# A change to a kernel

A Trainium2 kernel in raw Bass. Each change is traced through the code before it is run; then its result is given, and at the end why.

## The inputs

The reference program's inputs, by name, type and shape:

~~~text
x: float32 [12500, 64]
src: int32 [212500]
dst: int32 [212500]
edge_attr_64: float32 [212500, 64]
edge_weight1: float32 [212500, 1]
L0_gnn_conv1_Wl: float32 [64, 64]
L0_gnn_conv1_bl: float32 [64]
L0_gnn_conv1_Wr: float32 [64, 64]
L0_gnn_mlp_W1: float32 [64, 64]
L0_gnn_mlp_b1: float32 [64]
L0_gnn_mlp_W2: float32 [64, 64]
L0_gnn_mlp_b2: float32 [64]
L0_gnn_conv2_Wl: float32 [64, 64]
L0_gnn_conv2_bl: float32 [64]
L0_gnn_conv2_Wr: float32 [64, 64]
L1_gnn_u: float32 [16, 64]
L1_gnn_W1: float32 [128, 64]
L1_gnn_b1: float32 [64]
L1_gnn_g1: float32 [64]
L1_gnn_be1: float32 [64]
L1_gnn_W2: float32 [128, 64]
L1_gnn_b2: float32 [64]
L1_gnn_g2: float32 [64]
L1_gnn_be2: float32 [64]
L2_gnn_weight: float32 [64, 64]
L2_gnn_h_bias: float32 [64]
L3_gnn_W: float32 [64, 64]
L3_gnn_b: float32 [64]
~~~

## The kernel

This version passes the check below. Parts that the changes do not touch are left out, as marked.

~~~python
import concourse.bass as bass
from concourse import mybir
from contextlib import ExitStack
P = 128
N = 12500
E = 212500
H = 64
NT = -(-N // P)
NP = NT * P
C = 13
GROUPS = -(-E // (P * C))
# ... lines 12 to 17 stand in the diff
BN = TB * P
HB = BN // 2
DITERS = NB // 2
EPS = 1e-5
D = 4
BT = P // D
BATCHES = -(-NT * BT // P)
PAIR = NT * D // 2
SPAN = 16
BESIDE = 2
FC = -(-(GROUPS * C * P + P) // P // 4) * 4
# ... lines 29 to 40 left out
def gnn_program(nc, x_rows, x_feat, src_idx, dst_idx, src_flat, dst_flat, att, edge_feat, consts, valid, weights,
# ... lines 42 to 45 left out
    V, S, T = nc.vector, nc.scalar, nc.tensor
    ctx = ExitStack()
    with ctx:
        def sb(name, shape, dt=f32):
            return ctx.enter_context(nc.sbuf_tensor(name, shape, dt))
        def sem(name):
            return ctx.enter_context(nc.semaphore(name))
        def sems(name, n=2):
            return [sem(f"{name}{i}") for i in range(n)]
# ... lines 55 to 58 left out
        edge_h = dram("edge_h", [GROUPS, P, C * H])
# ... lines 60 to 62 left out
        feat = sb("feat", [P, NP + W])
        wide = sb("wide", [P, NP])
        rdeg = wide[0:H, :]
        att_s = wide[:, NP - GROUPS * C:NP].rearrange("p (g c) -> p g c", c=C)
        resid = sb("resid", [P, NT, H])
        hop = wide[:, 0:NT * H].rearrange("p (t f) -> p t f", f=H)
        dst_f = sb("dst_f", [P, GROUPS, C])
        idx = sb("idx", [P, RING, C], i32)
        gath = sb("gath", [P, 2, C, 2 * H])
        oneh = sb("oneh", [P, 2, C, W])
        area = sb("area", [P, 2 * BN + 2 * BN + 6 * TB * H + 2 * C * H])
        accum = area[:, 4 * BN + 6 * TB * H:].rearrange("p (s c f) -> p s c f", s=2, f=H)
        cst = sb("cst", [P, 2, P])
        ident, iota0 = cst[:, 0, :], cst[:, 1, :]
        val = sb("val", [P, NT])
        iota_w = sb("iota_w", [P, 1, W])
        group_w = sb("group_w", [P, 2, 2, C])
        ones = sb("ones", [P, P])
# ... lines 81 to 89 left out
        deg_n = sb("deg_n", [P, NT])
        dinv = sb("dinv", [P, NT])
        dinv2 = sb("dinv2", [P, NT])
        bn = sb("bn", [P, 4, H])
        bnz = sb("bnz", [H, 4])
        stats = sb("stats", [H, 2 * NB, 6])
        sta = area[:, 0:2 * BN].rearrange("p (s n) -> p s n", s=2)
        stb = area[:, 2 * BN:4 * BN].rearrange("p (s n) -> p s n", s=2)
# ... lines 98 to 103 stand in the diff
        TW = NT * P // 4
        NF = NT * H
        by_node = [t.rearrange("p (t f) -> p t f", f=H)
                   for t in (wide[:, 0:NF], wide[:, NF:2 * NF], feat[:, NP + W - NF:NP + W])]
        x_root, x_half, x_lin = by_node[0], wide[:, NF:2 * NF], by_node[2]
        y_lin, y_root, mean_x = by_node[0], by_node[2], by_node[2]
        slab = [wide[:, NF + u * TW:NF + (u + 1) * TW] for u in range(2)]
        rows1 = feat[:, 0:NT * ROWS // 2].bitcast(f16).rearrange("p (t f) -> p t f", f=ROWS)
# ... lines 112 to 117 left out
        low_oh = [flat_of(t)[:, 0:BT * P // 2].bitcast(f16).rearrange("p (g w k) -> p g w k", g=BT // BESIDE, k=BESIDE)
                  for t in (gath, oneh)]
# ... lines 120 to 142 left out
        scale = sb("scale", [P, 2, 2])
# ... lines 144 to 146 left out
        tile_in = [flat_of(t)[:, 0:TW] for t in (gath, oneh)]
# ... lines 148 to 150 left out
        banks = ctx.enter_context(nc.psum_tensor("banks", [P, 8, 512], f32))
        bank = [banks[:, i, :] for i in range(8)]
        window = [bank[7 * h][:, 0:W] for h in range(2)]
        iota_p = bank[3][:, 0:W]
        s_dst, s_par, s_att, s_xf, s_deg = sem("dst_in"), sem("params_in"), sem("att_in"), sem("xfeat_in"), sem("deg_moved")
        s_set = sem("constants_set")
        s_lim = sem("setup_steps")
        s_win = sem("windows_known")
        s_gate = sem("gate")
        s_pre = sem("pass_prepared")
        s_shift = sem("windows_shifted")
        s_pass = sem("pass_done")
        s_table = sem("table_stored")
        s_weighed = sem("onehots_placed")
        def hold(eng, s, value):
            eng.wait_ge(s, value)
            eng.sem_inc(s_gate, 1)
        class Pass:
            def __init__(self, name, gathers=True, sums=True):
# ... lines 170 to 173 left out
                self.onehot = sem(f"{name}_onehot")
                self.summed = sem(f"{name}_summed")
                self.added = sem(f"{name}_added")
        idx_in = sems("idx_in", RING)
        p_conv1, p_conv2, p_att = Pass("conv1"), Pass("conv2"), Pass("att")
        p_edge, p_msg = Pass("edge", sums=False), Pass("msg", gathers=False)
        p_hop = [Pass(f"hop{k}") for k in range(3)]
        s_ef = sems("edge_feat_in")
        s_emm = sem("edge_product")
        s_eh = sem("edge_act")
        s_esq = sem("edge_squared")
# ... lines 185 to 190 stand in the diff
        b_half, b_heads, b_res = sem("b_x_halves_in"), sem("b_lists_in"), sem("b_rows_in")
# ... lines 192 to 198 stand in the diff
        s_ok_in, s_ok = sem("counts_check_steps"), sem("counts_checked")
        h_in = [sems(f"h_slot{u}_half_in") for u in range(2)]
        h_mm, h_red, h_dve = sems("h_product", 4), sems("h_summed", 3), sems("h_steps", 3)
        s_mean_e = sem("edge_sums")
        s_bn, s_bnz, s_dg = sem("bn_steps"), sem("bnz_steps"), sem("degree_steps")
        class Turns:
            def __init__(self, name, steps, stores=True):
                self.turn, self.steps = sems(f"{name}_turn"), steps
                if stores:
                    self.stored = sems(f"{name}_stored")
            def wait(self, eng, i, h, step):
                eng.wait_ge(self.turn[h], i * self.steps + step)
                if eng is nc.scalar or eng is nc.gpsimd:
                    eng.sem_inc(s_gate, 1)
# ... lines 213 to 220 left out
        def n_windows(eng):
            eng.wait_ge(s_win, 1)
            return eng.value_load(span_i[0:1, 0:1], min_val=0, max_val=NP) // W + 1
        def group(t, g):
            return t[bass.ds(g, 1), :, :].rearrange("a p c -> (a p) c")
        def load_lists(sp, n_win, used, edge=False):
            with sp.Fori(0, n_win) as w:
                with sp.Fori(0, ITERS // 2) as j:
                    for v in range(2):
                        i = 2 * j + v
                        for h in range(2):
                            hold(sp, used, 2 * (w * ITERS + i) + h + 1)
                            sp.dma_start(idx[:, 2 * v + h, :], group(src_idx, 2 * i + h))\
                                .then_inc(idx_in[2 * v + h], 16)
                            if edge:
                                hold(sp, used, 2 * (w * ITERS + i) + h + 3)
                                sp.dma_start(eft[:, h, :], group(edge_feat, 2 * i + h)).then_inc(s_ef[h], 16)
        def gather(pool, p, n_win, windows, table, used, before):
            first = before[0] * n_win + before[1]
            with pool.Fori(0, windows) as w:
                with pool.Fori(0, ITERS // 2) as j:
                    for v in range(2):
                        for h in range(2):
                            slot = 2 * v + h
                            hold(pool, idx_in[slot], 16 * ((first + w) * (ITERS // 2) + j + 1))
                            hold(pool, used, 2 * (w * ITERS + 2 * j + v) + h + 3)
                            for c in range(C):
                                pool.indirect_dma_start(
                                    out=gath[:, h, c, 0:H], out_offset=None, in_=table[:, :],
                                    in_offset=bass.IndirectOffsetOnAxis(ap=idx[:, slot, c:c + 1], axis=0),
                                ).then_inc(p.rows_in[h], 16)
        def sum_groups(pe, p, n_win, rows_of, rows_are_in, width=H):
            pe.sem_inc(p.summed, RING)
            with pe.Fori(0, n_win) as w:
                with pe.Fori(0, ITERS // 2) as j:
                    for v in range(2):
                        i = 2 * j + v
                        for h in range(2):
                            q = 2 * (w * ITERS + i) + h
                            hold(pe, p.added, q + 1)
                            hold(pe, p.onehot, q + 1)
                            rows_are_in(pe, w * ITERS + i, h)
                            for c in range(C):
                                last = T.matmul(window[h][0:width, :], rows_of(h, c), oneh[:, h, c, :],
                                                start=(c == 0), stop=(c == C - 1))
                            last.then_inc(p.summed, 1)
        def gathered(p):
            return lambda pe, k, h: pe.wait_ge(p.rows_in[h], 16 * C * (k + 1))
        def add_windows(dve, p, n_win, before, width=H, weigh=False, scale=None):
            V.memset(feat[0:width, :], 0.0).then_inc(s_pre, 1)
            V.tensor_copy(iota_p, iota0).then_inc(s_pre, 1)
# ... lines 272 to 277 stand in the diff
                    if scale is not None:
                        scale(dve, w * ITERS + i, h)
# ... lines 280 to 288 stand in the diff
                        V.tensor_copy(group_w[:, h, 1, :], att_s[:, at, :].rearrange("p a c -> p (a c)"))\
                            .then_inc(s_weighed, 1)
                        hold(dve, s_weighed, q + 1)
                        hold(dve, p.summed, q + 3)
                        for c in range(C):
                            ins = V.tensor_scalar(oneh[:, h, c, :], iota_p, group_w[:, h, 0, c:c + 1],
                                                  group_w[:, h, 1, c:c + 1], ALU.is_equal, ALU.mult)
                    ins.then_inc(p.onehot, 1)
                def add(i, h):
                    q = 2 * (w * ITERS + i) + h
                    at = base_w[0:1, 2 * i + h:2 * i + h + 1] if isinstance(i, int) \
                        else base_w[0:1, bass.ds(2 * i + h, 1)]
                    first = dve.value_load(at, min_val=0, max_val=NP)
                    hold(dve, p.summed, q + RING + 1)
                    hold(dve, p.added, q + 2)
                    V.tensor_tensor(feat[0:width, bass.ds(first, W)], feat[0:width, bass.ds(first, W)],
                                    window[h][0:width, :], ALU.add).then_inc(p.added, 1)
                for v in range(2):
                    for h in range(2):
                        if v > 0:
                            add(v - 1, h)
                        place(v, h)
                with dve.Fori(1, ITERS // 2) as j:
                    for v in range(2):
                        for h in range(2):
                            add(2 * j + v - 1, h)
                            place(2 * j + v, h)
                for h in range(2):
                    add(ITERS - 1, h)
                hold(dve, p.added, 2 * ITERS * (w + 1) + 2)
                V.tensor_scalar(iota_p, iota_p, float(W), None, ALU.add).then_inc(s_shift, 1)
# ... lines 320 to 325 stand in the diff
                return t[lo:hi, bass.ds(b * BN, BN)]
            return t[lo:hi, bass.ds(b * BN + half * HB, HB)]
        def tiles(t, b):
            return t[:, bass.ds(b * TB, TB), :]
        def by_tile(t, b):
            return t[:, bass.ds(b * TB, TB)].rearrange("p (t o) -> p t o", o=1).to_broadcast([P, TB, H])
        def over_features(t):
            return t.rearrange("p (t o) -> p t o", o=1).to_broadcast([P, TB, H])
        def row_b(r):
            return row[:, r:r + 1, :].to_broadcast([P, TB, H])
# ... lines 336 to 341 left out
        def turns(eng, d, steps):
# ... lines 343 to 346 left out
            def run(i, parts):
                for _, h, back, step, work in sorted(parts, key=lambda part: part[:2]):
                    d.wait(eng, i - back, h, step)
                    ins = work(2 * (i - back) + h, h)
                    if ins is None:
                        eng.sem_inc(d.turn[h], 1)
# ... lines 353 to 358 left out
        def open_turns(pe, d):
            for h in range(2):
                pe.sem_inc(d.turn[h], 1)
        def store(sp, d, table):
            for h in range(2):
                sp.sem_inc(d.stored[h], 16)
            with sp.Fori(0, DITERS) as i:
                for h in range(2):
                    hold(sp, d.turn[h], (i + 1) * d.steps + 1)
                    sp.dma_start(table[bass.ds((2 * i + h) * BN, BN), :].rearrange("(t p) f -> p t f", p=P),
# ... lines 369 to 371 left out
            sp.sem_inc(s_table, 1)
        def stored(eng, d, i_block, h):
            hold(eng, d.stored[h], 16 * ((i_block - h) // 2) + 16)
        def feat_by_node(b, h):
            for t in range(TB):
                last = T.matmul(nb(h, 0)[:, t * H:(t + 1) * H], sta[0:H, h, t * P:(t + 1) * P], ident[0:H, 0:H],
                                start=True, stop=True)
            return last
        def node_by_feat(src):
            def work(b, h):
                for t in range(TB):
                    j, at = divmod(t, 4)
                    last = T.matmul(nb(h, 1 + j)[H:P, at * P:(at + 1) * P], nod[:, h, src, t, :], ident,
# ... lines 385 to 387 left out
        def take_feat(b, h):
            S.copy(sta[H:P, h, 0:4 * P], nb(h, 1)[H:P, 0:4 * P])
            return S.copy(sta[H:P, h, 4 * P:BN], nb(h, 2)[H:P, 0:3 * P])
        def times_w(w):
            def work(b, h):
                for t in range(TB):
                    last = T.matmul(nb(h, 3)[:, t * H:(t + 1) * H], sta[H:P, h, t * P:(t + 1) * P], wts[H:P, w, :],
# ... lines 395 to 397 left out
        def sums_to_sta(b, h):
            return S.copy(sta[0:H, h, :], blk(feat, 0, H, b))
        def ln_sum(b, h):
            return V.tensor_reduce(ln[:, h, 0, :], nod[:, h, 1, :, :], AX.X, ALU.add)
        def ln_center(b, h):
            return V.scalar_tensor_tensor(nod[:, h, 1, :, :], over_features(ln[:, h, 0, :]), -1.0 / H,
                                          nod[:, h, 1, :, :], ALU.mult, ALU.add)
        def ln_square(b, h):
            return S.activation(nod[:, h, 2, :, :], nod[:, h, 1, :, :], ACT.Square)
        def ln_var(b, h):
            return V.tensor_reduce(ln[:, h, 1, :], nod[:, h, 2, :, :], AX.X, ALU.add)
        def ln_std(b, h):
            return S.activation(ln[:, h, 1, :], ln[:, h, 1, :], ACT.Sqrt, bias=eps[:, :], scale=1.0 / H)
# ... lines 411 to 417 left out
        def keep_resid(b, h):
            return S.copy(tiles(resid, b), nod[:, h, 1, :, :])
# ... lines 420 to 423 left out
        def add_resid(b, h, j=0):
            return V.tensor_tensor(nod[:, h, 1, :, :], nodes(h, j), tiles(resid, b), ALU.add)
# ... lines 426 to 443 left out
        def scale_dve(dve, w, src, s):
            V.tensor_reduce(top[:, w:w + 1], src, AX.XY, ALU.max, apply_absolute_value=True).then_inc(s, 1)
            dve.wait_ge(s, 2)
            V.tensor_reduce(scale[0:1, w, 0:1], bank[7][0:1, 0:P], AX.X, ALU.max).then_inc(s, 1)
            dve.wait_ge(s, 3)
            V.tensor_scalar(scale[0:1, w, 1:2], scale[0:1, w, 0:1], 1e-30, 1.0 / TOP, ALU.max, ALU.mult).then_inc(s, 1)
            dve.wait_ge(s, 4)
            V.reciprocal(scale[0:1, w, 0:1], scale[0:1, w, 1:2]).then_inc(s, 1)
            dve.wait_ge(s, 6)
            V.tensor_copy(scale[:, w, :], bank[7][:, P:P + 2]).then_inc(s, 1)
        def scale_pe(pe, w, s):
# ... lines 455 to 457 left out
            T.matmul(bank[7][:, P:P + 2], ones[0:1, :], scale[0:1, w, :], start=True, stop=True).then_inc(s, 1)
        def high_act(act, w, to, src, s):
            act.wait_ge(s, 7)
            S.activation(to, src, ACT.Identity, scale=scale[:, w, 0:1]).then_inc(s, 1)
        def low_dve(dve, w, to, src, high, s):
            dve.wait_ge(s, 8)
            V.scalar_tensor_tensor(to, src, scale[:, w, 0:1], high, ALU.mult, ALU.subtract).then_inc(s, 1)
        def build_sp(sp):
            with sp.Fori(0, TITERS) as i:
                for u in range(2):
                    hold(sp, b_ev, GRP * (2 * i + u + 1))
                    sp.dma_start(counts[bass.ds(2 * i + u, 1), :, :].rearrange("a p n -> (a p) n"), slab[u])\
                        .then_inc(b_st[u], 16)
        def search_pool(pool):
            pool.wait_ge(b_tab, 16)
            pool.wait_ge(b_find, 8)
            for b in range(BATCHES):
                pool.indirect_dma_start(
                    out=fine_s[:, b, :], out_offset=None, in_=fine_heads[:, :],
                    in_offset=bass.IndirectOffsetOnAxis(ap=cell_i[:, 0, b:b + 1], axis=0)).then_inc(b_fine, 16)
            pool.wait_ge(b_find, 13)
            for b in range(BATCHES):
                wait(pool, b_pre, 11 * (b - 1))
                for q, flat in enumerate((src_flat, dst_flat)):
                    pool.indirect_dma_start(
                        out=raw[b % 2][:, q * P:(q + 1) * P], out_offset=None,
                        in_=flat.rearrange("p c -> (p c)").rearrange("(o e) -> o e", o=1),
                        in_offset=bass.IndirectOffsetOnAxis(ap=cell_i[:, 1, b:b + 1], axis=1)).then_inc(b_raw[b % 2], 16)
        def coarse_dve(dve):
# ... lines 487 to 491 left out
            V.tensor_scalar(iota_w[0:COARSE, 0, 0:COARSE], ident[0:COARSE, 0:COARSE], found[0:COARSE, 0, 0:1], None,
# ... lines 493 to 496 left out
            V.tensor_tensor(head_cmp, bank[4][:, 0:COARSE].rearrange("p (o c) -> p o c", o=1).to_broadcast(shape),
                            thr[:, :].rearrange("p (b o) -> p b o", o=1).to_broadcast(shape), ALU.is_lt)\
                .then_inc(b_find, 1)
            dve.wait_ge(b_find, 5)
            V.tensor_reduce(found[:, 0, :], head_cmp, AX.X, ALU.add).then_inc(b_find, 1)
            dve.wait_ge(b_find, 6)
            V.tensor_scalar(found[:, 0, :], found[:, 0, :], -1.0, 0.0, ALU.add, ALU.max).then_inc(b_find, 1)
            dve.wait_ge(b_find, 7)
            V.tensor_copy(cell_i[:, 0, :], found[:, 0, :]).then_inc(b_find, 1)
        def fine_dve(dve):
            dve.wait_ge(b_fine, 16 * BATCHES)
            V.tensor_tensor(fine_cmp, fine_s,
                            thr[:, :].rearrange("p (b o) -> p b o", o=1).to_broadcast([P, BATCHES, FINE]), ALU.is_lt)\
                .then_inc(b_find, 1)
            dve.wait_ge(b_find, 9)
            V.tensor_reduce(found[:, 1, :], fine_cmp, AX.X, ALU.add).then_inc(b_find, 1)
            dve.wait_ge(b_find, 10)
            V.tensor_scalar(found[:, 1, :], found[:, 1, :], -1.0, 0.0, ALU.add, ALU.max).then_inc(b_find, 1)
            dve.wait_ge(b_find, 11)
            V.scalar_tensor_tensor(found[:, 2, :], found[:, 0, :], float(FINE), found[:, 1, :], ALU.mult, ALU.add)\
                .then_inc(b_find, 1)
            dve.wait_ge(b_find, 12)
            V.tensor_scalar(cell_i[:, 1, :], found[:, 2, :], float(SPAN), None, ALU.mult).then_inc(b_find, 1)
        def fields_dve(dve, b, u, nth):
# ... lines 521 to 523 left out
            V.tensor_scalar(r_d, dst, thr[:, bass.ds(b, 1)], None, ALU.subtract).then_inc(b_pre, 1)
            wait(dve, b_turn, b)
            dve.wait_ge(b_pre, 11 * b + 2)
            V.scalar_tensor_tensor(lkv[:, 0, :], r_t, -64.0, src, ALU.mult, ALU.add).then_inc(b_pre, 1)
# ... lines 528 to 531 left out
            V.tensor_tensor(lkv[:, 1, :], r_t, r_h, ALU.add).then_inc(b_pre, 1)
            V.tensor_scalar(r_v, r_q, 0.0, None, ALU.is_equal).then_inc(b_pre, 1)
            V.tensor_scalar(r_w, r_o, 255.0, 1.0, ALU.mult, ALU.add).then_inc(b_pre, 1)
            dve.wait_ge(b_pre, 11 * b + 9)
            V.tensor_tensor(lkv[:, 2, :], r_v, r_w, ALU.mult).then_inc(b_pre, 1)
            V.tensor_reduce(caught[:, bass.ds(b, 1)], r_v, AX.X, ALU.add).then_inc(b_pre, 1)
        def build_dve(dve):
            fields_dve(dve, 0, 0, 0)
            def slot(j, k, i):
                if there(j):
                    u, bs, at = k % 2, k // 4, BT * (k % 4)
                    def field(q, n):
                        return lkv_t[:, bs, q, at:at + BT].rearrange("p (g o k) -> p g o k", o=1, k=BESIDE)\
                            .to_broadcast([P, BT // BESIDE, n, BESIDE])
                    def numbers(n):
                        return iota4[:, 0:n, :].rearrange("p (o w) k -> p o w k", o=1).to_broadcast([P, BT // BESIDE, n, BESIDE])
                    wait(dve, b_mm, GRP * (j - 1))
# ... lines 549 to 556 stand in the diff
                    at = bank[4 + (k - 3) % 2]
                    V.tensor_reduce(mean_x[:, bass.ds(j - 3, 1), :].rearrange("p t f -> p (t f)"),
                                    at[:, 0:2 * H].rearrange("p (a f) -> p f a", a=2), AX.X, ALU.add)
                    V.tensor_copy(deg_r[:, bass.ds(j - 3, 1)], at[:, 2 * H:2 * H + 1]).then_inc(b_kept, 1)
                if k % 4 == 1 and not (isinstance(j, int) and j // 4 + 1 >= BATCHES):
                    fields_dve(dve, 2 * i + k // 4 + 1, (k // 4 + 1) % 2, i + k // 4)
            over_slots(dve, 8, 13, slot)
        def build_pe(pe):
            def turn(b):
                pe.wait_ge(b_pre, 11 * (b + 1))
                wait(pe, b_ready, b)
                for q in range(3):
                    last = T.matmul(bank[6][:, q * P:(q + 1) * P], lkv[:, q, :], ident_h[:, 0, :], start=True, stop=True)
                last.then_inc(b_turn, 1)
            turn(0)
            pe.wait_ge(x_top, 9)
# ... lines 573 to 579 stand in the diff
                    last = T.matmul(bank[2 * (g % 2) + m // 2][:, 256 * (m % 2):256 * (m % 2) + PAIR],
                                    low_oh[u][:, side, :, at], pair_oh[u][:, side, :, at], start=True, stop=True)
                last.then_inc(b_mm, 1)
            def sums(j, k, g):
                u = (k - 1) % 2
                if g == 1:
                    hold(pe, b_ev, GRP * j)
                    if not (isinstance(j, int) and j - 2 <= 0):
                        hold(pe, b_kept, j - 2)
# ... lines 589 to 602 left out
        def build_act(act):
            def ready(b, u):
                act.wait_ge(b_turn, b + 1)
                S.copy(lkv_t[:, u, :, :].rearrange("p q e -> p (q e)"), bank[6][:, 0:3 * P]).then_inc(b_ready, 1)
            ready(0, 0)
            def slot(j, k, i):
                if there(j):
# ... lines 610 to 612 left out
                    for g in range(GRP):
                        act.wait_ge(b_mm, GRP * j + g + 1)
                        to = slab[u].bitcast(u16).rearrange("p (s n) -> p s n", s=NT)[:, :, 8 * g:8 * (g + 1)]
                        S.copy(to.rearrange("p s (b d) -> p b s d", d=2),
                               banks[:, 2 * (g % 2):2 * (g % 2) + 2, :].rearrange("p b (h n) -> p (b h) n", h=2)
                               [:, :, 0:PAIR].rearrange("p b (s d) -> p b s d", d=2)).then_inc(b_ev, 1)
# ... lines 619 to 621 left out
        def counts_in(sp, k, each=None):
            def tile(i, u):
                for half in range(2):
                    words = slice(half * TW // 2, (half + 1) * TW // 2)
                    hold(sp, h_mm[k], 2 * (2 * i + u) + half + 1)
                    sp.dma_start(tile_in[u][:, words],
                                 counts[bass.ds(2 * i + u, 1), :, words].rearrange("a p n -> (a p) n"))\
                        .then_inc(h_in[u][half], 16)
            if each is None:
# ... lines 631 to 653 left out
        def times_counts(pe, k, src):
            with pe.Fori(0, TITERS) as i:
                for u in range(2):
                    hold(pe, h_red[k - 1], 2 * i + u + 1)
                    to = bank[u][:, 0:2 * H]
                    T.matmul(to, ident_h[:, 1, :], parts[src][:, bass.ds(2 * i + u, 1), :, :]
                             .rearrange("p t a f -> p (t a f)"), start=True, stop=False)
                    product(pe, k, i, u, to, parts[src], False)
            if k < 3:
                pe.wait_ge(h_mm[k], 4 * TITERS + 4)
                pe.sem_inc(h_mm[k + 1], 4)
        def hop_dve(dve, k, to):
            dve.sem_inc(h_red[k - 1], 2)
            per = 4 if to is not None else 2
            with dve.Fori(0, TITERS) as i:
                for u in range(2):
                    at = bass.ds(2 * i + u, 1)
                    b = per * (2 * i + u)
                    hold(dve, h_mm[k], 2 * (2 * i + u) + 6)
                    V.tensor_reduce(nod[:, u, 0, 0, :], bank[u][:, 0:2 * H].rearrange("p (a f) -> p f a", a=2),
                                    AX.X, ALU.add).then_inc(h_dve[k - 1], 1)
                    hold(dve, h_dve[k - 1], b + 1)
                    dve.sem_inc(h_red[k - 1], 1)
                    if to is None:
                        V.tensor_scalar(hsum[:, at, :].rearrange("p t f -> p (t f)"), nod[:, u, 0, 0, :], dinv[:, at],
                                        1.0 / (PART_SCALE * COUNT_UNIT), ALU.mult, ALU.mult).then_inc(h_dve[k - 1], 1)
                        continue
                    V.tensor_scalar(nod[:, u, 1, 0, :], nod[:, u, 0, 0, :], dinv2[:, at], 1.0 / COUNT_UNIT,
                                    ALU.mult, ALU.mult).then_inc(h_dve[k - 1], 1)
                    hold(dve, h_dve[k - 1], b + 2)
                    def part(a):
                        return parts[to][:, at, a, :].rearrange("p t f -> p (t f)")
# ... lines 686 to 692 left out
        def back_to_rows(sp):
            sp.dma_start(rdeg, degree_row.to_broadcast([H, NP])).then_inc(s_deg, 16)
        def edges_to_sums_sp(sp, n_win):
            load_lists(sp, 1, s_eh, edge=True)
            for h in range(2):
                sp.wait_ge(s_est[h], 16 * ITERS + 16)
            sp.wait_ge(s_bn, 1)
            with sp.Fori(0, n_win) as w:
                with sp.Fori(0, ITERS) as i:
                    for h in range(2):
                        hold(sp, s_mul, 2 * (w * ITERS + i) + h + 1)
# ... lines 704 to 707 left out
            load_lists(sp, n_win, p_att.summed)
        @block.sync
        def _(sp):
            sp.dma_start(dst_w, dst_flat.rearrange("p c -> (p c)").rearrange("(r c) -> r c", r=COARSE)).then_inc(b_heads, 16)
            sp.dma_start(cst[:, :, :], consts).then_inc(s_dst, 16)
            sp.dma_start(wide[:, 0:C * GROUPS].bitcast(i32), dst_idx).then_inc(s_dst, 16)
# ... lines 714 to 728 left out
            with sp.If(ok > 0):
                for u in range(2):
                    sp.wait_ge(b_st[u], 16 * TITERS)
                for h in range(2):
                    sp.sem_inc(d_dense.stored[h], 16)
                def store_last(i, h):
                    hold(sp, d_dense.turn[h], i * d_dense.steps + 1)
                    sp.dma_start(tab_l1[bass.ds((2 * i - 2 + h) * BN, BN), :].rearrange("(t p) f -> p t f", p=P),
# ... lines 737 to 742 left out
                sp.sem_inc(s_table, 1)
# ... lines 744 to 749 left out
            with sp.Else():
                sp.wait_ge(s_fold, 2)
                sp.dma_start(resid[:, :, :], x_rows.rearrange("(t p) f -> p t f", p=P)).then_inc(b_res, 16)
                load_lists(sp, n_win, p_conv1.summed)
# ... lines 754 to 761 left out
                load_lists(sp, n_win, p_conv2.summed)
# ... lines 763 to 765 left out
                for k in range(3):
                    load_lists(sp, n_win, p_hop[k].summed)
                    store(sp, d_hop[k], tab_hop[k + 1] if k < 2 else out)
        def edges_to_sums_pool(pool, n_win, tables, before):
            pool.wait_ge(s_table, tables)
            gather(pool, p_edge, n_win, 1, tab_l1, s_eh, (before, 0))
            pool.wait_ge(s_bn, 10)
            pool.sem_inc(s_mul, 2)
            with pool.Fori(0, n_win) as w:
                with pool.Fori(0, ITERS) as i:
                    for h in range(2):
                        hold(pool, s_hl[h], 16 * (w * ITERS + i + 1))
                        hold(pool, s_msg, 2 * (w * ITERS + i) + h + 1)
                        pool.tensor_tensor(emsg[:, h, :, :], ebuf[:, h, :, :],
                                           bn[:, 1:2, :].to_broadcast([P, C, H]), ALU.mult).then_inc(s_mul, 1)
            pool.wait_ge(s_table, tables + 1)
            gather(pool, p_att, n_win, n_win, tab_l2, p_att.summed, (before, 1))
        @block.gpsimd
        def _(pool):
            pool.iota(thr[:, :], pattern=[[P * D, BATCHES]], base=0, channel_multiplier=D,
                      allow_small_or_imprecise_dtypes=True).then_inc(s_set, 1)
            pool.memset(ones[:, :], 1.0).then_inc(s_set, 1)
# ... lines 788 to 797 left out
            with pool.Else():
                pool.memset(gath[:, :, :, :], 1.0).then_inc(s_set, 1)
                pool.wait_ge(s_set, 7)
                gather(pool, p_conv1, n_win, n_win, x_rows, p_conv1.summed, (0, 0))
                pool.wait_ge(s_table, 1)
                gather(pool, p_conv2, n_win, n_win, tab_h2, p_conv2.summed, (1, 0))
                edges_to_sums_pool(pool, n_win, 2, 2)
                for k in range(3):
                    pool.wait_ge(s_table, 4 + k)
                    gather(pool, p_hop[k], n_win, n_win, tab_hop[k], p_hop[k].summed, (3 + k, 1))
        @block.scalar
        def _(act):
# ... lines 810 to 812 left out
            for g in range(NB):
# ... lines 814 to 816 left out
                S.copy(x_lin[:, g * TB:(g + 1) * TB, :], both[:, :, 0, :])
                S.copy(x_root[:, g * TB:(g + 1) * TB, :], both[:, :, 1, :]).then_inc(x_ev, 1)
# ... lines 819 to 821 left out
            S.activation(dinv[:, :], dinv2[:, :], ACT.Sqrt).then_inc(s_dg, 1)
            def in_halves(t):
                return t.rearrange("p (j n) -> p j n", j=2)
            def mlp_in(b, h):
                return S.activation(sta[0:H, h, :], two_banks(h, 0)[0:H, :], ACT.Relu, bias=col[0:H, C_BL1:C_BL1 + 1])
            def mlp_mid(b, h):
                return S.activation(in_halves(stb[0:H, h, :]), banks[0:H, 4 * h + 2:4 * h + 4, 0:HB], ACT.Relu,
                                    bias=col[0:H, C_B1:C_B1 + 1])
            def mlp_out(b, h):
                return S.activation(in_halves(sta[0:H, h, :]), banks[0:H, 4 * h:4 * h + 2, 0:HB], ACT.Identity,
                                    bias=col[0:H, C_B2:C_B2 + 1])
            def keep_lin(b, h):
                return S.copy(tiles(y_lin, b), hi_lo(h, 2)[:, :, 0, :])
# ... lines 835 to 838 left out
            def relu(to, j0, c):
                def work(b, h):
                    for j in range(2):
                        last = S.activation(halves(to, h, 0, H)[j], nb(h, j0 + j)[0:H, 0:HB], ACT.Relu,
                                            bias=col[0:H, c:c + 1])
                    return last
                return work
            def h_to_root(b, h):
                for j in range(2):
                    last = S.activation(blk(feat, H, P, b, j), nb(h, j)[H:P, 0:HB], ACT.Identity,
                                        bias=col[H:P, C_B2:C_B2 + 1])
                return last
            def root_to_sta(b, h):
                return S.copy(sta[H:P, h, :], blk(feat, H, P, b))
            def sta_to_root(b, h):
                return S.copy(blk(feat, H, P, b), sta[H:P, h, :])
            def z_to_feat(b, h):
                for j in range(2):
                    last = S.activation(blk(feat, 0, H, b, j), nb(h, j)[0:H, 0:HB], ACT.Identity,
                                        bias=col[0:H, C_BZ:C_BZ + 1])
                return last
            def z_silu(b, h):
                return S.activation(sta[0:H, h, :], blk(feat, 0, H, b), ACT.Silu, scale=bnz[:, 2:3], bias=bnz[:, 3:4])
            def keep_hop(b, h):
                return S.copy(tiles(hop, b), nod[:, h, 0, :, :])
            def take_hsum(b, h):
                return S.copy(nod[:, h, 1, :, :], tiles(hsum, b))
            def edges_to_sums_act(n_win):
                for h in range(2):
                    act.sem_inc(s_est[h], 16)
                with act.Fori(0, ITERS) as i:
                    for h in range(2):
                        hold(act, s_eh, 2 * i + h + RING + 1)
                        hold(act, s_eacc[1], 2 * i + h + 1)
                        S.activation(emsg[:, h, :, :], ebuf[:, h, :, :], ACT.Square).then_inc(s_esq, 1)
                        act.dma_start(group(edge_h, 2 * i + h), ebuf[:, h, :, :].rearrange("p c f -> p (c f)"))\
                            .then_inc(s_est[h], 16)
                act.wait_ge(s_bn, 5)
                S.activation(bn[:, 2, :], bn[:, 1, :], ACT.Sqrt, bias=eps[:, :]).then_inc(s_bn, 1)
                act.sem_inc(s_msg, 2)
                with act.Fori(0, n_win) as w:
# ... lines 880 to 887 stand in the diff
                S.activation(bnz[:, 2:3], bnz[:, 1:2], ACT.Sqrt, bias=eps[0:H, :]).then_inc(s_bnz, 1)
                act.wait_ge(s_bnz, 7)
                turns(act, d_l1, [(1, z_silu), *ln_act(4), (11, keep_resid), (13, take_feat)])
            n_win = n_windows(act)
            ok = counts_hold(act)
            with act.If(ok > 0):
                turns(act, d_dense, [*ln_act(5), (12, keep_resid), (14, take_feat), (15, sta_to_root)])
                edges_to_sums_act(n_win)
# ... lines 896 to 899 left out
            with act.Else():
                turns(act, d_conv1, [(2, relu(sta, 0, C_BL1)), (4, relu(stb, 2, C_B1)), (6, h_to_root)])
                act.wait_ge(s_dg, 12)
                S.activation(dinv[:, :], dinv2[:, :], ACT.Sqrt).then_inc(s_dg, 1)
# ... lines 904 to 915 left out
        def _(pe):
            pe.wait_ge(s_set, 6)
            pe.wait_ge(b_find, 3)
            T.matmul(bank[4][:, 0:COARSE], ones[0:COARSE, :], iota_w[0:COARSE, 0, 0:COARSE], start=True, stop=True)\
# ... lines 920 to 925 left out
            T.matmul(bank[2][:, 0:P], ones[:, :], diag[:, :], start=True, stop=True)
# ... lines 927 to 931 left out
            for g in range(NB):
                half, at = divmod(g, NB // 2)
                lo, hi = half * H, (half + 1) * H
                wait(pe, x_ev, g - 3)
                for t in range(TB):
                    last = T.matmul(bank[2 * (g % 4) + t // 4][:, (t % 4) * P:(t % 4 + 1) * P],
                                    x_half[lo:hi, (at * TB + t) * P:(at * TB + t + 1) * P],
# ... lines 939 to 945 left out
            T.matmul(bank[6][:, 0:3], ones[:, :], chk[:, 0:3], start=True, stop=True)
# ... lines 947 to 952 left out
            def mlp_layer(w, to, src):
                def work(b, h):
                    pe.sem_inc(s_gate, 1)
# ... lines 956 to 960 left out
            def mlp_by_node(b, h):
                for t in range(TB):
                    last = T.matmul(nb(h, 2 + t // 4)[:, (t % 4) * P:(t % 4 + 1) * P], sta[0:H, h, t * P:(t + 1) * P],
# ... lines 964 to 966 left out
            turns(pe, d_mlp, [(3, mlp_by_feat), (5, mlp_layer(W_MLP1, 2, sta)), (7, mlp_layer(W_MLP2, 0, stb)),
# ... lines 968 to 975 left out
            def mlp1(b, h):
                pe.sem_inc(s_gate, 1)
                for j in range(2):
                    last = T.matmul(nb(h, 2 + j)[0:H, 0:HB], wts[0:H, W_MLP1, :], halves(sta, h, 0, H)[j],
# ... lines 980 to 989 left out
            def conv2(b, h):
                for t in range(TB):
                    last = T.matmul(nb(h, 0)[:, t * H:(t + 1) * H], sta[:, h, t * P:(t + 1) * P], wts[:, W_CONV2, :],
# ... lines 993 to 1004 left out
            def edges_to_sums_pe():
                def add_up(n, src, first, last):
                    for lo, hi in ((0, CA), (CA, C)):
                        ins = T.matmul(bank[n][:, 0:(hi - lo) * H], ones[:, :],
                                       src[:, lo:hi, :].rearrange("p c f -> p (c f)"),
                                       start=first and lo == 0, stop=last and hi == C)
                    return ins
                pe.wait_ge(s_eacc[0], 1)
                pe.sem_inc(s_eacc[1], 2)
                add_up(4, accum[:, 0, :, :], True, False)
                add_up(5, accum[:, 0, :, :], True, False)
                with pe.Fori(0, ITERS) as i:
                    for h in range(2):
                        hold(pe, s_eh, 2 * i + h + RING - 1)
                        pe.wait_ge(s_ef[h], 16 * (i + 1))
                        for c in range(C):
                            half, at = divmod(c, CA)
                            last = T.matmul(bank[2 * h + half][:, at * H:(at + 1) * H],
                                            eft[half * H:(half + 1) * H, h, at * P:(at + 1) * P],
                                            wts[half * H:(half + 1) * H, W_L1E, :], start=True, stop=True)
                        last.then_inc(s_emm, 1)
                    for h in range(2):
                        hold(pe, s_eh, 2 * i + h + RING + 1)
                        add_up(4, ebuf[:, h, :, :], False, False)
                        hold(pe, s_esq, 2 * i + h + 1)
                        add_up(5, emsg[:, h, :, :], False, False).then_inc(s_eacc[1], 1)
# ... lines 1031 to 1038 stand in the diff
                turns(pe, d_l1, [(2, feat_by_node), (11, node_by_feat(1)), (14, times_w(W_L2))])
                sum_groups(pe, p_att, n_win, lambda h, c: gath[:, h, c, 0:H], gathered(p_att))
            ok = counts_hold(pe)
            with pe.If(ok > 0):
                pe.wait_ge(y_top, 10)
                pe.sem_inc(h_mm[0], 4)
                open_turns(pe, d_dense)
                turns(pe, d_dense, [(1, dense), (12, node_by_feat(1)), (15, times_w(W_L1X))])
                edges_to_sums_pe()
                hold(pe, p_att.summed, GROUPS * n_win + RING)
                pe.sem_inc(h_mm[1], 4)
# ... lines 1050 to 1061 left out
            with pe.Else():
                sum_groups(pe, p_conv1, n_win, lambda h, c: gath[:, h, c, :], gathered(p_conv1), width=P)
# ... lines 1064 to 1069 left out
                sum_groups(pe, p_conv2, n_win, lambda h, c: gath[:, h, c, 0:H], gathered(p_conv2))
# ... lines 1071 to 1075 left out
                for k in range(3):
                    sum_groups(pe, p_hop[k], n_win, lambda h, c: gath[:, h, c, 0:H], gathered(p_hop[k]))
# ... lines 1078 to 1081 left out
        def _(dve):
            coarse_dve(dve)
            dve.wait_ge(s_dst, 32)
            V.tensor_copy(dst_f[:, :, :].rearrange("p g c -> p (g c)"),
                          wide[:, 0:C * GROUPS].bitcast(i32)).then_inc(s_lim, 1)
            dve.wait_ge(s_lim, 1)
            V.tensor_reduce(diag[:, :], dst_f[:, :, :], AX.X, ALU.min).then_inc(s_lim, 1)
            V.tensor_reduce(base_f[:, :], dst_f[:, :, :], AX.X, ALU.max).then_inc(s_lim, 1)
# ... lines 1090 to 1101 left out
            V.tensor_tensor(dst_f[:, :, :], dst_f[:, :, :],
                            base_f[:, :].rearrange("p (g o) -> p g o", o=1).to_broadcast([P, GROUPS, C]),
                            ALU.subtract).then_inc(s_lim, 1)
            dve.wait_ge(s_lim, 14)
            dve.sem_inc(s_win, 1)
# ... lines 1107 to 1110 left out
            def fold_bias(r):
                V.tensor_tensor(resid[:, :, :], resid[:, :, :], row[:, r:r + 1, :].to_broadcast([P, NT, H]), ALU.add)\
# ... lines 1113 to 1122 left out
            V.tensor_scalar(deg_n[:, :], deg_r[:, :], 1.0 / COUNT_UNIT, 1.0, ALU.mult, ALU.add).then_inc(s_dg, 1)
            V.tensor_scalar(rmean[:, :], deg_r[:, :], 1.0 / COUNT_UNIT, 1.0, ALU.mult, ALU.max).then_inc(s_dg, 1)
            V.tensor_reduce(chk[:, 0:1], caught[:, :], AX.X, ALU.add).then_inc(s_ok_in, 1)
            V.tensor_reduce(chk[:, 1:2], caught[:, :], AX.X, ALU.max).then_inc(s_ok_in, 1)
            V.tensor_reduce(chk[:, 2:3], deg_r[:, :], AX.X, ALU.add).then_inc(s_ok_in, 1)
# ... lines 1128 to 1131 left out
            V.tensor_scalar(by_mean[:, 0, :], rmean[:, :], scale[:, 0, 1:2], 1.0 / COUNT_UNIT, ALU.mult, ALU.mult)\
# ... lines 1133 to 1136 left out
            V.tensor_scalar(chk[0:1, 0:1], bank[6][0:1, 0:1], float(E), None, ALU.is_equal).then_inc(s_ok_in, 1)
            V.tensor_reduce(chk[0:1, 3:4], bank[6][0:1, P:2 * P], AX.X, ALU.max).then_inc(s_ok_in, 1)
            V.tensor_scalar(chk[0:1, 2:3], bank[6][0:1, 2:3], float(E) * COUNT_UNIT, None, ALU.is_equal)\
                .then_inc(s_ok_in, 1)
            dve.wait_ge(s_ok_in, 7)
            V.scalar_tensor_tensor(chk[0:1, 1:2], chk[0:1, 3:4], float(P - 1), chk[0:1, 0:1], ALU.is_le, ALU.mult)\
# ... lines 1143 to 1146 left out
            dve.sem_inc(s_ok, 1)
            def mlp_mean(b, h):
                return V.tensor_tensor(nod[:, h, 0, :, :], tiles(mean_x, b), by_tile(by_mean[:, 0, :], b), ALU.mult)
            def mlp_plus(b, h):
                return V.tensor_tensor(nod[:, h, 0, :, :], nod[:, h, 0, :, :], tiles(x_root, b), ALU.add)
# ... lines 1152 to 1158 left out
            V.tensor_scalar(by_mean[:, 1, :], rmean[:, :], scale[:, 1, 1:2], 1.0 / COUNT_UNIT, ALU.mult, ALU.mult)\
                .then_inc(y_top, 1)
            dve.wait_ge(s_fold, 1)
            V.tensor_tensor(resid[:, :, :], resid[:, :, :], y_root, ALU.add).then_inc(s_fold, 1)
# ... lines 1163 to 1177 left out
            def plus_row(d, j, r):
                def work(b, h):
                    stored(dve, d, b, h)
                    return V.tensor_tensor(nod[:, h, 0, :, :], nodes(h, j), row_b(r), ALU.add)
                return work
            def mean_to_sta(b, h):
                return V.tensor_tensor(sta[0:H, h, :], blk(feat, 0, H, b), blk(rdeg, 0, H, b), ALU.mult)
            def plus_bias(r):
                def work(b, h):
                    return V.tensor_tensor(nod[:, h, 1, :, :], nod[:, h, 1, :, :], row_b(r), ALU.add)
# ... lines 1188 to 1190 left out
            def both_parts(b, h):
                hold(dve, h_mm[0], 2 * TB * (b + 1) + 4)
                return V.tensor_reduce(nod[:, h, 1, :, :], hi_lo(h, 0).rearrange("p t a f -> p t f a"), AX.X, ALU.add)
            def to_mean(b, h):
                return V.tensor_tensor(nod[:, h, 1, :, :], nod[:, h, 1, :, :], by_tile(by_mean[:, 1, :], b), ALU.mult)
            def plus_resid(b, h):
                return V.tensor_tensor(nod[:, h, 1, :, :], nod[:, h, 1, :, :], tiles(resid, b), ALU.add)
            def edges_to_sums_dve(n_win, before):
                V.memset(accum[:, 0, :, :], 0.0).then_inc(s_eacc[0], 1)
                dve.sem_inc(s_eh, RING)
                with dve.Fori(0, ITERS) as i:
                    for h in range(2):
                        q = 2 * i + h
                        hold(dve, p_edge.rows_in[h], 16 * C * (i + 1))
# ... lines 1205 to 1207 left out
                        for half, (lo, hi) in enumerate(((0, CA), (CA, C))):
                            last = V.tensor_tensor(
                                ebuf[:, h, lo:hi, :], gath[:, h, lo:hi, 0:H],
                                bank[2 * h + half][:, 0:(hi - lo) * H].rearrange("p (c f) -> p c f", f=H), ALU.add)
                        last.then_inc(s_eh, 1)
                dve.wait_ge(s_bn, 1)
                for n in range(2):
                    V.tensor_reduce(bn[:, 2 + n, :], bank[4 + n][:, 0:CA * H].rearrange("p (c f) -> p f c", f=H), AX.X,
                                    ALU.add).then_inc(s_mean_e, 1)
# ... lines 1217 to 1232 left out
                def shift_acts(dve, k, h):
                    hold(dve, s_mul, 2 * k + h + 3)
                    V.tensor_tensor(emsg[:, h, :, :], emsg[:, h, :, :], bn[:, 3:4, :].to_broadcast([P, C, H]), ALU.add)\
# ... lines 1236 to 1313 left out
            with dve.Else():
# ... lines 1315 to 1329 left out
                V.tensor_scalar(deg_n[:, :], bank[2][:, 0:NT], 1.0, None, ALU.add).then_inc(s_dg, 1)
# ... lines 1331 to 1398 left out
~~~

## The check

Each version is built for the chip and then run in the instruction-level simulator with its race detector on. The run must end, and the outputs must be finite and agree with the reference within bounds. A version can fail by a data race, a semaphore race, a deadlock, NaN or inf, wrong values, a read of memory that it has not written, or a refusal by the build. The simulator fills memory that was never written with NaN and refuses most reads of bytes that still belong to an earlier tile. The race detector takes semaphore waits and drains, with what follows from them, as order. Queue order serves between TensorE's matmuls and transposes, except in the row-tile case below; on another engine it does not order a compute instruction's write after an earlier compute instruction's read, whatever the distance. It also counts as data races, when nothing orders them, two engines on one PSUM bank and 32-partition quadrant, reads included; two matmuls from different row tiles of one tiling mode into one bank and quadrant; and two Pool instructions in which different Q7 cores both read or both write the same 16 partitions, the cores being counted from each operand's start partition. A wait on an engine's compute instruction covers its earlier compute instructions. Most reads of SBUF or PSUM bytes last written under another tensor's name are refused, padding included.

## Change 1, to the kernel above

~~~diff
--- before.py
+++ after.py
@@ -12,6 +12,7 @@
 ITERS = GROUPS // 2
 CA = (C + 1) // 2
 CB = C - CA
+CD = 10
 W = 128
 TB = 7
 NB = NT // TB
@@ -98,6 +99,7 @@
         nod = area[:, 4 * BN:4 * BN + 6 * TB * H].rearrange("p (s a t f) -> p s a t f", s=2, a=3, f=H)
         ln = sb("ln", [P, 2, 3, TB])
         eft = sta
+        apart = sta[:, :, 0:(C - CD) * W].rearrange("p s (c w) -> p s c w", w=W)
         ebuf = stb[:, :, 0:C * H].rearrange("p s (c f) -> p s c f", f=H)
         emsg = area[:, 4 * BN:4 * BN + 6 * TB * H].rearrange("p (s n) -> p s n", s=2)[:, :, 0:C * H]\
             .rearrange("p s (c f) -> p s c f", f=H)
@@ -185,6 +187,7 @@
         s_eacc = sems("edge_accumulated")
         s_est = sems("edge_stored")
         s_hl, s_mul = sems("act_loaded"), sem("act_scaled")
+        a_hot, a_ready = sem("act_hot_steps"), sem("act_window")
         s_mad, s_msg = sem("act_shifted"), sem("message")
         s_fold = sem("residual_steps")
         s_mean, s_zmean = sem("mean_steps"), sem("z_means")
@@ -192,7 +195,7 @@
         b_find, b_fine, b_tab = sem("b_search_steps"), sem("b_fine_heads_in"), sem("b_fine_table")
         b_raw = sems("b_spans_in")
         b_pre, b_turn, b_ready = sem("b_fields"), sem("b_turned"), sem("b_fields_by_edge")
-        b_low, b_oh, b_mm, b_ev = sem("b_low_onehots"), sem("b_onehots"), sem("b_products"), sem("b_counts")
+        b_oh, b_mm, b_ev = sem("b_onehot_steps"), sem("b_products"), sem("b_counts")
         b_st = sems("b_stored")
         b_sum, b_kept = sem("b_conv1_sums"), sem("b_conv1_kept")
         x_mm, x_ev, x_top, y_top = sem("x_products"), sem("x_kept"), sem("x_scale_steps"), sem("y_scale_steps")
@@ -272,6 +275,8 @@
             V.tensor_copy(base_w[:, :], base_i[:, :]).then_inc(s_pre, 1)
             dve.wait_ge(s_pre, 3 * (before + 1))
             dve.sem_inc(p.added, 2)
+            if scale is not None:
+                dve.sem_inc(a_ready, 1)
             with dve.Fori(0, n_win) as w:
                 def place(i, h):
                     q = 2 * (w * ITERS + i) + h
@@ -280,9 +285,10 @@
                     at = bass.ds(2 * i + h, 1)
                     if not weigh:
                         hold(dve, p.summed, q + 3)
+                        n = C if scale is None else CD
                         ins = V.tensor_tensor(
-                            oneh[:, h, :, :], iota_p.rearrange("p (o w) -> p o w", o=1).to_broadcast([P, C, W]),
-                            dst_f[:, at, :].rearrange("p a (c o) -> p (a c) o", o=1).to_broadcast([P, C, W]),
+                            oneh[:, h, 0:n, :], iota_p.rearrange("p (o w) -> p o w", o=1).to_broadcast([P, n, W]),
+                            dst_f[:, at, 0:n].rearrange("p a (c o) -> p (a c) o", o=1).to_broadcast([P, n, W]),
                             ALU.is_equal)
                     else:
                         V.tensor_copy(group_w[:, h, 0, :], dst_f[:, at, :].rearrange("p a c -> p (a c)"))
@@ -320,6 +326,8 @@
                 V.tensor_scalar(base_w[:, :], base_w[:, :], float(W), float(NP), ALU.add, ALU.min)\
                     .then_inc(s_shift, 1)
                 hold(dve, s_shift, 2 * (n_win * before + w + 1))
+                if scale is not None:
+                    dve.sem_inc(a_ready, 1)
             dve.sem_inc(s_pass, 1)
         def blk(t, lo, hi, b, half=None):
             if half is None:
@@ -549,8 +557,8 @@
                     if k % 4 == 0:
                         dve.wait_ge(b_ready, 2 * i + k // 4 + 1)
                     V.tensor_tensor(pair_oh[u], field(1, PAIR), numbers(PAIR), ALU.is_equal)
-                    V.tensor_tensor(low_oh[u], field(0, P), numbers(P), ALU.is_equal).then_inc(b_low, 1)
-                    dve.wait_ge(b_low, j + 1)
+                    V.tensor_tensor(low_oh[u], field(0, P), numbers(P), ALU.is_equal).then_inc(b_oh, 1)
+                    dve.wait_ge(b_oh, 2 * j + 1)
                     V.tensor_tensor(low_oh[u], low_oh[u], field(2, P), ALU.mult).then_inc(b_oh, 1)
                 if there(j - 3):
                     hold(dve, b_sum, j - 2)
@@ -573,7 +581,7 @@
             def blocks(j, k, g):
                 u = k % 2
                 if g == 0:
-                    pe.wait_ge(b_oh, j + 1)
+                    pe.wait_ge(b_oh, 2 * j + 2)
                 wait(pe, b_ev, GRP * j + g - 1)
                 for m in range(4):
                     side, at = divmod(4 * g + m, BESIDE)
@@ -880,8 +888,19 @@
                     with act.Fori(0, ITERS) as i:
                         for h in range(2):
                             q = 2 * (w * ITERS + i) + h
+                            hold(act, a_ready, w + 1)
+                            S.copy(group_w[:, h, 0, CD:C], dst_f[:, bass.ds(2 * i + h, 1), CD:C]
+                                   .rearrange("p a c -> p (a c)")).then_inc(a_hot, 1)
+                            hold(act, a_hot, 3 * q + 1)
+                            for c in range(CD, C):
+                                last = S.activation(apart[:, h, c - CD, :], iota_p, ACT.Abs, scale=-1.0,
+                                                    bias=group_w[:, h, 0, c:c + 1])
+                            last.then_inc(a_hot, 1)
+                            hold(act, a_hot, 3 * q + 2)
+                            hold(act, p_msg.summed, q + 3)
+                            S.activation(oneh[:, h, CD:C, :], apart[:, h, :, :], ACT.Relu, scale=-1.0, bias=ones[:, 0:1])\
+                                .then_inc(a_hot, 1)
                             hold(act, s_mad, q + 1)
-                            hold(act, p_msg.summed, q + 3)
                             S.activation(gath[:, h, :, 0:H], emsg[:, h, :, :], ACT.Silu).then_inc(s_msg, 1)
                 turns(act, d_z, [(2, z_to_feat)])
                 act.wait_ge(s_bnz, 2)
@@ -1031,8 +1050,10 @@
                 add_up(4, accum[:, 0, :, :], False, True)
                 last = add_up(5, accum[:, 0, :, :], False, True)
                 last.then_inc(s_bn, 1)
-                sum_groups(pe, p_msg, n_win, lambda h, c: gath[:, h, c, 0:H],
-                           lambda pe, k, h: pe.wait_ge(s_msg, 2 * k + h + 3))
+                def messages(pe, k, h):
+                    hold(pe, a_hot, 3 * (2 * k + h) + 3)
+                    pe.wait_ge(s_msg, 2 * k + h + 3)
+                sum_groups(pe, p_msg, n_win, lambda h, c: gath[:, h, c, 0:H], messages)
                 open_turns(pe, d_z)
                 turns(pe, d_z, [(1, zlin)])
                 open_turns(pe, d_l1)
~~~

### Trace

1. The hunks in order.
- `CD = 10`: chunks 10 to 12 are split off from `C = 13`.
- `apart`: a view of `sta` in `area`, 3 × 128 = 384 columns per slot `h`.
- New semaphores `a_hot`, `a_ready`.
- `b_low` is removed; `b_oh` counts both steps.
- `add_windows`: `dve.sem_inc(a_ready, 1)` before the window loop when `scale` is given.
- `place`: VectorE writes `oneh[:, h, 0:10, :]` only, when `scale` is given.
- A second `a_ready` increment at the end of each window.
- `build_dve`: two `b_oh` increments per slot, inner wait `2 * j + 1`.
- `blocks`: TensorE waits `b_oh >= 2 * j + 2`.
- ScalarE message loop: a copy `dst_f` → `group_w[:, h, 0, 10:13]`, three `Abs` from `iota_p` (bank 3) into `apart`, one `Relu` into `oneh[:, h, 10:13, :]`; the `p_msg.summed` hold moves up.
- TensorE `messages`: adds a hold on `a_hot >= 3q + 3`.

2. Constants. NT = 98, NB = 14, BN = 896. GROUPS = ceil(212500 / 1664) = 128, ITERS = 64. `apart` takes 384 of 896 columns per slot, inside `sta`. The semaphore count is net +1; no new SBUF tensor.

3. `b_oh`. Slot j increments to 2j+1 with the `is_equal` into `low_oh[u]` and to 2j+2 with the multiply. j = 0: VectorE waits 1, TensorE waits 2. j = 50: 101 and 102. j = 97: 195 and 196. Both increments come from VectorE instructions, and the first is awaited before the second is issued, so each value has one producer. The wait at 2j+2 also covers the earlier `pair_oh` write on that engine. Closed by `pe.wait_ge(b_oh, 2 * j + 2)`.

4. `a_ready`. The first increment follows `dve.wait_ge(s_pre, 3 * (before + 1))`, so `V.tensor_copy(iota_p, iota0)` is complete. Later increments follow `hold(dve, s_shift, ...)`, so the shift of `iota_p` is complete. ScalarE waits w+1. Can the next increment overtake that wait? The shift follows `hold(dve, p.added, 2 * ITERS * (w + 1) + 2)`; the last adds wait on `p.summed`; those matmuls follow `hold(pe, a_hot, 3q + 3)` for q up to 128w+127; `a_hot` rises only after ScalarE's `a_ready` hold. The same chain orders the shift's write after all `Abs` reads of window w. Both questions end on that `a_hot` hold.

5. `a_hot`. Per q: the copy gives 3q+1, the last `Abs` 3q+2, the `Relu` 3q+3. q = 0: 1, 2, 3. q = 63: 190, 191, 192. q = 127: 382, 383, 384. ScalarE waits 3q+1 and 3q+2; TensorE waits 3q+3. The copy of q+1 is issued without a wait on 3q+3, but all increments come from one engine, and the Trainium skill page "PSUM — Partial Sum Buffer" states that the ScalarE queue is strict FIFO. Is a stall possible? `summed` starts at RING; `p.summed, q + RING + 1` marks group q done and slots run `2 * v + h` = 0..3, so RING = 4 and `summed >= q + 3` means group q−2 is done. ScalarE q needs TensorE q−2; TensorE q needs ScalarE q. No cycle forms.

6. Reuse of `group_w` and `apart` on ScalarE. The copy of q+2 overwrites `group_w[:, h, 0, 10:13]`, read by the `Abs` of q; `hold(act, a_hot, 3q + 2)` lies between. The `Abs` of q+2 overwrites `apart[:, h]`, read by the `Relu` of q; the hold at 3(q+1)+1 waits on a later ScalarE instruction, which covers that `Relu`. `apart` aliases `eft`, last read by the edge matmuls; `act.wait_ge(s_bn, 5)` precedes the loop and the first `s_bn` increment is TensorE's later `add_up`. The name stays `area`, and `Abs` writes all 384 columns before `Relu` reads them. `emsg` lies at `4 * BN` and `ebuf` in `stb`, so neither overlaps.

7. `oneh`. ScalarE writes chunks 10..12 after `hold(act, p_msg.summed, q + 3)`, VectorE chunks 0..9 after the same value; the bytes are disjoint and in SBUF. TensorE holds both `p.onehot` and `a_hot`. The moved `summed` hold still precedes the `Silu` write into `gath`. Values: relu(1 − |dst − iota|) is 1 at equality and 0 at any other integer distance, matching `is_equal`. The `gath` write keeps its cover through that earlier hold.

8. Bank 3. `iota_p = bank[3][:, 0:W]`, all 128 partitions. ScalarE now reads it in three `Abs` per q. VectorE reads it in `place(q)` through `iota_p.rearrange(...).to_broadcast([P, n, W])`. Does anything order the two reads? The Trainium skill page "PSUM — Partial Sum Buffer" states that any two engines on one bank and quadrant collide, a ScalarE read against a VectorE read included, and the check counts this as a data race.

9. Trip q = 0. VectorE: `sem_inc(a_ready, 1)`, `scale(dve, 0, 0)` (holds `s_mul >= 3`, produced by Pool), `hold(dve, p.summed, 3)`, already met at 4, then the bank 3 read. ScalarE: `a_ready >= 1`, copy, `a_hot >= 1`, three bank 3 reads.
- ScalarE after VectorE? Before its `Abs` it waits on `a_ready` and `a_hot` only. The `a_ready` increment precedes VectorE's read. `hold(act, s_mad, q + 1)` comes after the `Abs`, and the shift add behind `s_mad` is itself issued before the one-hot read. No order in this direction.
- VectorE after ScalarE? VectorE never waits on `a_hot` in the diff. `s_mul >= 3` comes from Pool's first multiply, which holds `s_hl` and `s_msg >= 1`, met by `act.sem_inc(s_msg, 2)` ahead of the loop. No order in this direction either.
The body of `shift_acts` after line 1235 is left out; at q = 0 no printed producer links it to the `Abs`.

10. Later trips. For q = 64, ScalarE's knowledge of VectorE comes from `s_mad >= 64` and from `summed >= 66` (group 61), which covers VectorE's one-hot reads up to q = 61 only. VectorE's `summed >= 67` covers ScalarE up to q = 62. The reads of q = 63 and 64 on the two engines stay unordered, and q = 127 has the same shape. Before the change ScalarE did not touch bank 3 in this pass. The message pass runs in both branches by way of `edges_to_sums_act`, so the conflict is reached in either.

11. Legality. ScalarE may read PSUM; the bias operands are fp32 `[P, 1]` SBUF pointers at static offsets, and `ones` is set by Pool at start. The Trainium skill page "ScalarE: Activation LUTs" lists abs and relu as present in every table set, so no set conflict arises with `Silu`. Whether the builder offers `ACT.Abs` is not printed.

12. Weighing. The semaphore counts of steps 3 to 5 close, the SBUF reuse of steps 6 and 7 closes, and the values agree. The one fault is the pair of unordered reads of bank 3 by ScalarE and VectorE, present from q = 0 on every schedule because no wait links them. The forecast is a data race reported as a PSUM bank conflict at the start of the message pass.

Verdict before the run: it fails with a data race (chance of passing: 5 in 100).

### Result

The version failed with a data race.

~~~text
PsumBankConflict: PSUM bank conflict (core 0): Activation READ(banks) and the earlier DVE READ(banks) both use PSUM bank 3, partitions 0-31, and nothing orders them: the earlier instruction is DVE instruction #1276 and engine Activation is only synchronized with DVE instructions through #1272.
Prior Instruction I-15474 : DVE TensorTensor out=[dt.float32@oneh_set+1664:[[3328, 128], [1, 1280]]] in=[dt.float32@banks_set+1536:[[4096, 128], [0, 10], [1, 128]], dt.float32@dst_f_set+13:[[1664, 128], [1, 10], [0, 128]]] op=AluOpType.is_equal  update:S[msg_onehot]++1
Current Instruction I-5207 : ACT Activation out=[dt.float32@area_set:[[7936, 128], [1, 128]]] in=[dt.float32@banks_set+1536:[[4096, 128], [1, 128]], dt.float32@group_w_set+10:[[52, 128], [1, 1]], -1, 0] func=ActivationFunctionType.Abs 
~~~

## Trying a fix

Steps 8 and 9 found this: DVE instruction #1276 is the ten-chunk `is_equal` read of bank 3, partitions 0-31, Activation's read is the `Abs` on `iota_p`, and its knowledge ends at #1272. A repair must take ScalarE off PSUM, through a window-wise SBUF copy.

~~~diff
--- before.py
+++ after.py
@@ -101,4 +101,5 @@
         eft = sta
         apart = sta[:, :, 0:(C - CD) * W].rearrange("p s (c w) -> p s c w", w=W)
+        iota_a = sta[:, 0, (C - CD) * W:(C - CD + 1) * W]
         ebuf = stb[:, :, 0:C * H].rearrange("p s (c f) -> p s c f", f=H)
         emsg = area[:, 4 * BN:4 * BN + 6 * TB * H].rearrange("p (s n) -> p s n", s=2)[:, :, 0:C * H]\
@@ -277,5 +278,5 @@
             dve.sem_inc(p.added, 2)
             if scale is not None:
-                dve.sem_inc(a_ready, 1)
+                V.tensor_copy(iota_a, iota_p).then_inc(a_ready, 1)
             with dve.Fori(0, n_win) as w:
                 def place(i, h):
@@ -328,5 +329,6 @@
                 hold(dve, s_shift, 2 * (n_win * before + w + 1))
                 if scale is not None:
-                    dve.sem_inc(a_ready, 1)
+                    V.tensor_copy(iota_a, iota_p).then_inc(a_ready, 1)
+                    hold(dve, a_ready, w + 2)
             dve.sem_inc(s_pass, 1)
         def blk(t, lo, hi, b, half=None):
@@ -894,5 +896,5 @@
                             hold(act, a_hot, 3 * q + 1)
                             for c in range(CD, C):
-                                last = S.activation(apart[:, h, c - CD, :], iota_p, ACT.Abs, scale=-1.0,
+                                last = S.activation(apart[:, h, c - CD, :], iota_a, ACT.Abs, scale=-1.0,
                                                     bias=group_w[:, h, 0, c:c + 1])
                             last.then_inc(a_hot, 1)
~~~

ScalarE reads only SBUF for its one-hots. `iota_a` takes columns 384 to 511 of slot 0 of `sta`, beside `apart`, so no space is added. Each copy follows the wait on `iota_p`; overwriting is ordered by `p.added`, `p.summed` and `a_hot`, and the hold at w + 2 finishes the last bank 3 read before `s_pass`. The remaining risk is a left-out user of `sta` or a second hidden fault, which weighs little against the closed chains. Chance of passing: 82 in 100.

The patched version passed the check.

The run confirms that taking ScalarE off bank 3 removes the reported conflict; the patched version was not run on a chip. The patch cures the fault and keeps the split of the one-hots. The sentence "A repair must take ScalarE off PSUM" is too strict: an order between the two reads, or a copy of `iota_p` in a bank that no other engine accesses at that time, would also meet the rule. The patch adds one VectorE copy of `iota_p` before the first window and one at the end of each window, and VectorE waits for the latter. No run tested `hold(dve, a_ready, w + 2)` alone, so its need is not proven.

## Why change 1 failed

The rule comes from the check and agrees with the Trainium skill page "PSUM — Partial Sum Buffer": two engines on one bank and quadrant collide, reads included. Before the change VectorE alone read `iota_p` in this pass, which protected these lines. A chip could be harmed where the two reads overlap in time: that page reports status 1004 and wrong data for overlapping ScalarE and VectorE reads.

The trace in hindsight. Step 8 decided it and step 9 confirmed it; the reported VectorE read is that of h = 1, likely q = 1, not q = 0's, with the same missing wait.

Step 10 is likely false in "covers VectorE's one-hot reads up to q = 61 only": `s_mad >= 64` marks the shift add of q = 63, issued after the one-hot of q = 62, so cover reaches q = 62; the `s_mad` increment is left out. Its finding for q = 63 and 64 stands.

The result settles step 11's doubt: `ACT.Abs` builds. Left-out lines carried the value RING = 4 in step 5, the rest of `shift_acts` in step 9, and part of step 10's "both branches": ScalarE's call in its `Else` is not printed, though Pool's `Else` does call `edges_to_sums_pool`.

To carry over. When part of one engine's work moves to another engine, check whether any operand of the moved instruction is a PSUM view; if any other engine reads or writes that bank and 32-partition quadrant, look for an order between the two accesses, by a wait or by a chain of waits through other engines.
